# A change to a kernel

A Trainium2 kernel in Tile for eight cores. Each change is traced through the code before it is run; then its result is given, and at the end why.

## The inputs

From the reference program:

~~~python
kernel_name = 'mk_prb_d2_jaxref_r8_bf2dc6'
~~~

The reference program's inputs, by name, type and shape, before any split over the cores:

~~~text
L0_attn_x: bfloat16 [8, 512, 128]
L0_attn_W_in: bfloat16 [384, 128]
L0_attn_conv_w: bfloat16 [192, 1, 4]
L0_attn_conv_b: bfloat16 [192]
L0_attn_W_g: bfloat16 [384, 192]
L0_attn_b_g: bfloat16 [384]
L0_attn_forget_base: bfloat16 [192]
L0_attn_W_out: bfloat16 [128, 192]
L0_ffn_router_w: bfloat16 [128, 16]
L0_ffn_router_b: bfloat16 [16]
L0_ffn_w1: bfloat16 [16, 128, 256]
L0_ffn_b1: bfloat16 [16, 256]
L0_ffn_w2: bfloat16 [16, 256, 128]
L0_ffn_b2: bfloat16 [16, 128]
L1_attn_Wk: bfloat16 [128, 16]
L1_attn_Wv: bfloat16 [128, 16]
L1_attn_Wq: bfloat16 [8, 128, 16]
L1_attn_Wp: bfloat16 [128, 128]
L1_attn_bp: bfloat16 [128]
L1_ffn_Wg: bfloat16 [8, 128]
L1_ffn_W1: bfloat16 [8, 256, 128]
L1_ffn_b1: bfloat16 [8, 256]
L1_ffn_A1: bfloat16 [8, 16, 128]
L1_ffn_B1: bfloat16 [8, 256, 16]
L1_ffn_W2: bfloat16 [8, 128, 256]
L1_ffn_b2: bfloat16 [8, 128]
L1_ffn_A2: bfloat16 [8, 16, 256]
L1_ffn_B2: bfloat16 [8, 128, 16]
L1_ffn_W3: bfloat16 [8, 256, 128]
L1_ffn_b3: bfloat16 [8, 256]
L1_ffn_A3: bfloat16 [8, 16, 128]
L1_ffn_B3: bfloat16 [8, 256, 16]
~~~

## The kernel

This version passes the check below.

~~~python
import concourse.tile as tile
import concourse.bass as bass
from concourse import mybir
from concourse.masks import make_identity
from concourse.replica_groups import PhysicalAddress, get_dma_mask_from_physical, logical_to_physical_core_id
F32 = mybir.dt.float32
BF = mybir.dt.bfloat16
AF = mybir.ActivationFunctionType
ALU = mybir.AluOpType
AX = mybir.AxisListType
ALL8 = ("core_a", "core_b", "hbm")
def input_shard_spec():
    spec = {"L0_attn_x": (ALL8, None, None)}
    for n in ("W1", "A1", "B1", "W2", "A2", "B2", "W3", "A3", "B3"):
        spec["L1_ffn_" + n] = (ALL8, None, None)
    for n in ("b1", "b3"):
        spec["L1_ffn_" + n] = (ALL8, None)
    return spec
def kernel(tc, ins, outs):
    nc = tc.nc
    out = outs[0]
    with tc.tile_pool(name="const", bufs=1) as cp, \
         tc.tile_pool(name="work", bufs=2) as wp, \
         tc.tile_pool(name="ps", bufs=1, space=bass.MemoryType.PSUM) as pp:
        with tc.manual_schedule():
            body(tc, nc, ins, out, cp, wp, pp)
def body(tc, nc, ins, out, cp, wp, pp):
    PE, V, S, G, SY = nc.tensor, nc.vector, nc.scalar, nc.gpsimd, nc.sync
    def mm(o, l, r, start=False, stop=True):
        return PE.matmul(o, l, r, start=start, stop=stop, skip_group_check=True)
    cdram = nc.dram_tensor("c_scratch", [16, 512], BF)
    gdram = nc.dram_tensor("g_scratch", [8, 512], BF)
    def T(shape, dt, name, tag=None):
        return cp.tile(shape, dt, name=name, tag=tag or name)
    def mmps(shape=(128, 512), dt=F32, name="mm"):
        return pp.tile(list(shape), dt, name=name, tag="mm", bufs=3)
    def scps(name="sc"):
        return pp.tile([128, 2, 512], F32, name=name, tag="sc", bufs=2)
    I0 = lambda n: ins["L0_attn_" + n]
    F0 = lambda n: ins["L0_ffn_" + n]
    L = lambda n: ins["L1_ffn_" + n]
    flat = lambda a: a.rearrange("p a b -> p (a b)")
    tokn = lambda a: a.rearrange("p (q n) -> p n q", n=4)
    x_tok = T([128, 4, 128], BF, "x_tok")
    win_n = T([96, 4, 128], BF, "win_n")
    vcol = T([96, 2, 2], BF, "vcol")
    cw = T([96, 2, 4], BF, "cw")
    wg_n = T([96, 4, 192], BF, "wg_n")
    rw0 = T([128, 16], BF, "rw0")
    rb0 = T([128, 16], BF, "rb0")
    w1s = T([128, 16, 256], BF, "w1s")
    wbc = T([128, 16, 256], BF, "wbc")
    w2s = T([128, 16, 2, 128], BF, "w2s")
    wgT = T([97, 2, 384], BF, "wgT")
    wo_n = T([128, 192], BF, "wo_n")
    b2p = T([128, 128], BF, "b2p")
    ident = T([128, 128], BF, "ident")
    a13 = T([16, 2, 128], BF, "a13")
    bc13 = T([128, 2, 2], BF, "bc13")
    w1n = T([128, 2, 128], BF, "w1n")
    w3n = T([128, 2, 128], BF, "w3n")
    w2n = T([128, 256], BF, "w2n")
    a2 = T([16, 256], BF, "a2")
    b1n = T([128, 2, 16], BF, "b1n")
    b3n = T([128, 2, 16], BF, "b3n")
    b2n = T([128, 16], BF, "b2n")
    b2q = T([128, 128], BF, "b2q")
    wgn = T([8, 128], BF, "wgn")
    wqn = T([128, 8, 16], BF, "wqn")
    wkn = T([128, 16], BF, "wkn")
    wvn = T([128, 16], BF, "wvn")
    wpn = T([128, 128], BF, "wpn")
    SY.dma_start(out=x_tok[:], in_=I0("x")[0].rearrange("(p n) d -> p n d", n=4))
    S.dma_start(out=vcol[:, 0, :], in_=I0("forget_base").rearrange("(j p) -> p j", p=96))
    SY.dma_start(out=win_n[:], in_=I0("W_in").rearrange("(j p) d -> p j d", p=96))
    S.dma_start(out=cw[:], in_=I0("conv_w").rearrange("(j p) o k -> p j (o k)", p=96))
    SY.dma_start(out=rw0[:], in_=F0("router_w")[:, :])
    def ld_w1(e0, e1):
        SY.dma_start(out=w1s[1:128, e0:e1, :], in_=F0("w1")[e0:e1, 1:128].rearrange("e h i -> h e i"))
        SY.dma_start(out=wbc[1:128, e0:e1, :],
                     in_=F0("w1")[e0:e1, 0].rearrange("(o e) i -> o e i", o=1).to_broadcast([127, e1 - e0, 256]))
    def ld_w2(e0, e1):
        SY.dma_start(out=w2s[:, e0:e1], in_=F0("w2")[e0:e1].rearrange("e (p k) h -> p e k h", k=2))
    SY.dma_start(out=wg_n[:], in_=I0("W_g").rearrange("(j p) k -> p j k", p=96))
    SY.dma_start(out=w1s[0:1, :, :], in_=F0("b1").rearrange("(o e) i -> o e i", o=1))
    ld_w1(0, 2)
    SY.dma_start(out=rb0[:], in_=F0("router_b").rearrange("(o e) -> o e", o=1).to_broadcast([128, 16]))
    SY.dma_start(out=vcol[:, 1, :], in_=I0("conv_b").rearrange("(j p) -> p j", p=96))
    ld_w1(2, 6)
    SY.dma_start(out=wgT[96:97, 1, :], in_=I0("b_g").rearrange("(o c) -> o c", o=1))
    ld_w1(6, 11)
    SY.dma_start(out=wo_n[:], in_=I0("W_out")[:, :])
    ld_w1(11, 16)
    ld_w2(0, 5)
    ld_w2(5, 10)
    SY.dma_start(out=w2n[:], in_=L("W2")[0])
    SY.dma_start(out=a2[:], in_=L("A2")[0])
    SY.dma_start(out=b2n[:], in_=L("B2")[0])
    S.preload_act_table_set("natural_log_exp_and_others")
    make_identity(nc, ident[:])
    onep = T([128, 1], F32, "onep")
    rowsel = T([128, 2], F32, "rowsel")
    xnT = T([128, 516], BF, "xnT")
    xb0 = T([96, 512], BF, "xb0")
    xb1 = T([97, 512], BF, "xb1")
    w2f = T([128, 512], BF, "w2f")
    cT0 = T([128, 512], BF, "cT0")
    kone = T([128, 1], F32, "kone")
    jm = T([128, 4], F32, "jm")
    va = T([128, 4, 17], BF, "va")
    eps5 = T([128, 1], F32, "eps5")
    V.memset(eps5[:], 1e-5)
    V.memset(onep[:], 1.0 + 1e-6)
    V.memset(rowsel[:, 0:1], 1.0)
    V.memset(rowsel[:, 1:2], 0.0)
    V.memset(rowsel[0:1, 0:1], 0.0)
    V.memset(rowsel[0:1, 1:2], 1.0)
    V.memset(xnT[:, 0:4], 0.0)
    V.memset(flat(wbc[0:1, 0:6, :]).bitcast(F32), 0.0)
    V.memset(w2f[:].bitcast(F32), 0.0)
    V.tensor_reduce(jm[:], ident[:].rearrange("p (j r) -> p j r", r=32), axis=AX.X, op=ALU.add)
    V.tensor_reduce(kone[:], ident[:].rearrange("p (j r) -> p r j", r=32)[:, 16, :], axis=AX.X, op=ALU.add)
    V.memset(va[:], 1.0)
    jmb = T([128, 4], BF, "jmb")
    V.tensor_copy(jmb[:], jm[:])
    G.memset(cT0[:].bitcast(F32), 0.0)
    G.memset(xb1[96:97, :], 1.0)
    G.memset(b2p[:], 0.0)
    G.memset(b2q[:], 0.0)
    G.memset(flat(wbc[0:1, 6:16, :]).bitcast(F32), 0.0)
    def fill(n, w=512):
        t = mmps(name="fill")
        for i in range(n):
            mm(t[:, 0:w], ident[:], w2f[:, 0:w], start=True)
    warm = mmps(name="warm")
    for i in range(16):
        mm(warm[:, 0:128], ident[:], ident[:], start=True)
    class Router:
        def __init__(s, lg, E, topk, nm):
            s.lg, s.E, s.topk, s.nm = lg, E, topk, nm
            s.m8 = T([128, 4, 8], F32, "m8" + nm)
            s.ex = T([128, 4, E], F32, "ex" + nm)
            s.t2 = T([128, 4, E], F32, "t2" + nm)
            s.mk = T([128, 4, E], F32, "mk" + nm)
            s.dn = T([128, 4], F32, "dn" + nm)
            s.cb = T([128, 4, E], BF, "cbt" + nm)
        def bce(s, a):
            return a.to_broadcast([128, 4, s.E])
        def a0(s):
            for n in range(4):
                V.max(s.m8[:, n, :], s.lg[:, n, :])
            V.tensor_tensor(s.ex[:], s.lg[:], s.bce(s.m8[:, :, 0:1]), ALU.subtract)
        def a1(s):
            S.activation(s.ex[:], s.ex[:], AF.Tanh, scale=0.5)
            V.tensor_tensor(s.mk[:], s.lg[:], s.bce(s.m8[:, :, s.topk - 1:s.topk]), ALU.is_ge)
        def a1e(s):
            S.activation(s.ex[:], s.ex[:], AF.Exp)
            V.tensor_tensor(s.mk[:], s.lg[:], s.bce(s.m8[:, :, s.topk - 1:s.topk]), ALU.is_ge)
        def b(s):
            V.tensor_scalar(s.t2[:], s.ex[:], -1.0, 1.0, ALU.mult, ALU.add)
            V.reciprocal(s.t2[:], s.t2[:])
        def c0(s):
            V.scalar_tensor_tensor(s.ex[:], s.ex[:], 1.0, s.t2[:], ALU.add, ALU.mult)
            s.c0e()
        def c0e(s):
            V.tensor_tensor(s.ex[:], s.ex[:], s.mk[:], ALU.mult)
            V.tensor_reduce(s.dn[:], s.ex[:], axis=AX.X, op=ALU.add)
            V.reciprocal(s.dn[:], s.dn[:])
            V.tensor_tensor(s.cb[:], s.ex[:], s.bce(s.dn[:].rearrange("p (n o) -> p n o", o=1)), ALU.mult)
        def bcast(s, scratch, bc, e0, e1):
            src = scratch[e0:e1, :].rearrange("(o e) t -> o e t", o=1).to_broadcast([128, e1 - e0, 512])
            SY.dma_start(out=bc[:, e0:e1, :], in_=src)
    accY = pp.tile([128, 4, 128], F32, name="accY", tag="acc", bufs=1)
    xpT = T([128, 512], BF, "xpT")
    xr = xnT[:, 4:516]
    xrn = tokn(xr)
    diag = T([96, 2, 4, 96], BF, "diag")
    wgate = T([128, 2, 96], BF, "wgate")
    wconv = T([128, 2, 4, 96], BF, "wconv")
    sp = T([96, 4], F32, "sp")
    cal = T([96, 2], F32, "cal")
    cb96 = T([96, 2], F32, "cb96")
    lg0 = T([128, 4, 16], F32, "lg0")
    cb0 = T([128, 16, 512], BF, "cb0")
    r0 = Router(lg0, 16, 4, "r0")
    xbs = [xb0, xb1]
    hms = [wp.tile([128, 2, 512], BF, name="hm", tag="hm", bufs=16) for e in range(16)]
    hss = {}
    tfi = [T([96, 2, 512], F32, f"tfi{j}") for j in range(2)]
    us = [T([96, 512], BF, f"u{j}") for j in range(2)]
    tcs = [T([96, 512], F32, f"tc{j}") for j in range(2)]
    als = [T([96, 512], F32, f"al{j}") for j in range(2)]
    a2s = [T([96, 512], F32, f"a2t{j}") for j in range(2)]
    bes = [T([96, 512], BF, f"be{j}") for j in range(2)]
    hs_ = [T([96, 512], BF, f"h{j}") for j in range(2)]
    gt = T([96, 2, 512], BF, "gt")
    woT = T([96, 2, 128], BF, "woT")
    mine = T([128, 768], BF, "mine")
    wall = T([128, 8, 768], BF, "wall")
    bT = T([16, 640], BF, "bT")
    w13c = T([128, 2, 2, 128], BF, "w13c")
    a13c = T([16, 2, 128], BF, "a13c")
    wq4 = T([128, 2, 4, 32], BF, "wq4")
    wk4 = T([128, 4, 32], BF, "wk4")
    cmask = T([128, 128], BF, "cmask")
    cwide = T([128, 512], BF, "cwide")
    Mp = T([128, 4, 2, 128], BF, "Mp")
    gT = T([128, 512], BF, "gT")
    wgT1 = T([128, 8], BF, "wgT1")
    every = T([128, 2, 8, 256], BF, "every")
    x2T = T([128, 512], BF, "x2T")
    x2p = T([128, 512], BF, "x2p")
    ps = {}
    class Norm:
        def __init__(s, src, dst, dstp, nm):
            s.src, s.dst, s.dstp, s.nm = src, tokn(dst), tokn(dstp), nm
            s.st = [T([128, 2, 6], F32, f"st{nm}{h}") for h in range(2)]
            s.mv = [T([128, 2, 2], F32, f"mv{nm}{h}") for h in range(2)]
            s.rs = [T([128, 2], F32, f"rs{nm}{h}") for h in range(2)]
            s.xn = [T([128, 2, 128], BF, f"xn{nm}{h}") for h in range(2)]
            s.pt = {}
        def stats(s, h):
            for n in range(2):
                V.bn_stats(s.st[h][:, n, :], s.src[:, 2 * h + n, :])
            for n in range(2):
                V.bn_aggr(s.mv[h][:, n, :], s.st[h][:, n, :])
        def rstd(s, h):
            S.activation(s.rs[h][:], s.mv[h][:, :, 1], AF.Ln, bias=eps5[:, 0:1])
            S.activation(s.rs[h][:], s.rs[h][:], AF.Exp, scale=-0.5)
        def apply(s, h):
            for n in range(2):
                V.tensor_scalar(s.xn[h][:, n, :], s.src[:, 2 * h + n, :], s.mv[h][:, n, 0:1], s.rs[h][:, n:n + 1],
                                ALU.subtract, ALU.mult)
        def turn(s, h):
            s.pt[h] = mmps(shape=(128, 256), dt=BF, name="pt" + s.nm)
            for n in range(2):
                PE.transpose(s.pt[h][:, n * 128:(n + 1) * 128], s.xn[h][:, n, :], ident[:])
        def out(s, h, act):
            evac(S if act else V, s.dst[:, 2 * h:2 * h + 2, :], s.pt[h][:].rearrange("p (n q) -> p n q", n=2))
        def outp(s, h):
            V.tensor_scalar(s.dstp[:, 2 * h:2 * h + 2, :], s.pt[h][:].rearrange("p (n q) -> p n q", n=2),
                            rowsel[:, 0:1], rowsel[:, 1:2], ALU.mult, ALU.add)
    n0 = Norm(x_tok, xr, xpT[:], "0")
    n1 = Norm(accY, x2T[:], x2p[:], "1")
    def evac(eng, o, i):
        if eng is S:
            S.activation(o, i, AF.Copy)
        else:
            V.tensor_copy(o, i)
    def F(n):
        for i in range(n):
            mm(accY[:, 0, :], ident[:], w2f[:, 0:128])
    def SP_():
        S.activation(sp[:, 0:2], vcol[:, 0, :], AF.Abs)
        S.activation(sp[:, 0:2], sp[:, 0:2], AF.Exp, scale=-1.0)
        S.activation(sp[:, 0:2], sp[:, 0:2], AF.Ln, bias=1.0)
    def cal_():
        V.tensor_scalar(sp[:, 2:4], vcol[:, 0, :], 0.0, None, ALU.max)
        V.tensor_tensor(sp[:, 0:2], sp[:, 0:2], sp[:, 2:4], ALU.add)
        V.tensor_scalar(cal[:], sp[:, 0:2], -4.0, None, ALU.mult)
        V.tensor_copy(cb96[:], vcol[:, 1, :])
    def table(name):
        return lambda: S.preload_act_table_set(name)
    def res():
        mm(flat(accY[:]), ident[:], flat(x_tok[:]), start=True)
    def diag_(j):
        V.tensor_tensor(diag[:, j],
                        ident[0:96, 0:96].rearrange("p (o c) -> p o c", o=1).to_broadcast([96, 4, 96]),
                        cw[:, j].rearrange("p (k o) -> p k o", o=1).to_broadcast([96, 4, 96]), ALU.mult)
    def pd():
        for i, n in enumerate(("1", "3")):
            G.dma_start(out=(w1n, w3n)[i][:], in_=L("W" + n)[0].rearrange("(p k) d -> p k d", k=2))
            G.dma_start(out=(b1n, b3n)[i][:], in_=L("B" + n)[0].rearrange("(p k) r -> p k r", k=2))
            G.dma_start(out=bc13[:, i, :], in_=L("b" + n)[0].rearrange("(p k) -> p k", k=2))
            G.dma_start(out=a13[:, i, :], in_=L("A" + n)[0])
    def pg():
        p = ps["g"] = mmps(name="pg")
        for j in range(2):
            mm(p[:, j * 96:(j + 1) * 96], win_n[:, j, :], ident[0:96, 0:96], start=(j == 0))
    def wga():
        V.tensor_copy(flat(wgate[:]), ps["g"][:, 0:192])
    def pc():
        p = ps["c"] = scps(name="pc")
        for j in range(2):
            mm(p[:, j, 0:384], win_n[:, 2 + j, :], flat(diag[:, j]), start=True)
    def wcv():
        evac(S, wconv[:].rearrange("p j k c -> p j (k c)"), ps["c"][:, :, 0:384])
    def plg0():
        p = ps["lg"] = mmps(name="plg")
        for n in range(4):
            mm(p[:, n * 16:(n + 1) * 16], xrn[:, n, :], rw0[:], start=(n == 0))
    def lg():
        V.tensor_tensor(lg0[:], ps["lg"][:, 0:64].rearrange("p (n e) -> p n e", n=4),
                        rb0[:].rearrange("p (o e) -> p o e", o=1).to_broadcast([128, 4, 16]), ALU.add)
    def rT0():
        p = ps["rT"] = mmps(dt=BF, name="pcT0")
        for n in range(4):
            PE.transpose(p[0:16, n * 128:(n + 1) * 128], r0.cb[:, n, :], ident[:])
    def cTc():
        V.tensor_copy(tokn(cT0[0:16, :]), ps["rT"][0:16, :].rearrange("p (n q) -> p n q", n=4))
        SY.dma_start(out=cdram[:, :], in_=cT0[0:16, :])
        SY.dma_start(out=b2p[0:16, :], in_=F0("b2")[:, :])
        SY.dma_start(out=wqn[:], in_=ins["L1_attn_Wq"].rearrange("q c d -> c q d"))
        SY.dma_start(out=wkn[:], in_=ins["L1_attn_Wk"][:, :])
        SY.dma_start(out=wgn[:], in_=L("Wg")[:, :])
        r0.bcast(cdram, cb0, 0, 2)
        r0.bcast(cdram, cb0, 2, 6)
        ld_w2(10, 16)
        r0.bcast(cdram, cb0, 6, 11)
        r0.bcast(cdram, cb0, 11, 16)
        SY.dma_start(out=wvn[:], in_=ins["L1_attn_Wv"][:, :])
        SY.dma_start(out=wpn[:], in_=ins["L1_attn_Wp"][:, :])
        SY.dma_start(out=b2q[0:8, :], in_=L("b2")[:, :])
        SY.dma_start(out=b2q[8:9, :], in_=ins["L1_attn_bp"].rearrange("(o c) -> o c", o=1))
    def px(j):
        p = ps["x", j] = mmps(name="px")
        for k in range(4):
            mm(p[0:96, :], wconv[:, j, k, :], xnT[:, 1 + k:1 + k + 512], start=(k == 0))
    def xb(j):
        if j in (0, 1):
            V.tensor_scalar(xbs[j][0:96, :], ps["x", j][0:96, :], cb96[:, j:j + 1], None, ALU.add)
        else:
            S.activation(xbs[j][0:96, :], ps["x", j][0:96, :], AF.Identity, bias=cb96[:, j:j + 1])
    def pw(kb):
        p = ps["w", kb] = mmps(name="pw")
        for g in range(4):
            mm(p[0:96, g * 96:(g + 1) * 96], wg_n[:, g, kb * 96:(kb + 1) * 96], ident[0:96, 0:96], start=(g == 0))
    def wg(kb):
        evac(V if kb in (1,) else S, wgT[0:96, kb, :], ps["w", kb][0:96, 0:384])
    def ga(j):
        p = ps["f", j] = scps(name="pfi")
        for i in range(2):
            mm(p[0:96, i, :], wgT[0:96, 0, i * 192 + j * 96:i * 192 + (j + 1) * 96], xb0[:], start=True)
            mm(p[0:96, i, :], wgT[0:97, 1, i * 192 + j * 96:i * 192 + (j + 1) * 96], xb1[:])
    def TF(j):
        S.activation(tfi[j][:], ps["f", j][0:96], AF.Tanh, scale=0.5)
    def u(j):
        V.scalar_tensor_tensor(us[j][:], tfi[j][:, 1, :], 1.0, xbs[j][0:96, :], ALU.add, ALU.mult)
    def tc_(j):
        G.tensor_scalar(tcs[j][:], tfi[j][:, 0, :], 1.0, cal[:, j:j + 1], ALU.add, ALU.mult)
    def pgt():
        p = ps["gt"] = scps(name="pgt")
        for j in range(2):
            mm(p[0:96, j, :], wgate[:, j, :], xr, start=True)
    def GT():
        S.activation(gt[:], ps["gt"][0:96], AF.Gelu)
    def w1(e):
        (V if e in (0, 1) else G).tensor_tensor(w1s[:, e, :], w1s[:, e, :], wbc[:, e, :], ALU.subtract)
    def H(e):
        p = ps["h", e] = scps(name="ph")
        for k in range(2):
            mm(p[:, k, :], w1s[:, e, k::2], xpT[:], start=True)
    def GE(e):
        S.activation(hms[e][:], ps["h", e][:], AF.Gelu)
    def s_(e, k):
        (G if (e, k) in ((2, 1), (3, 1), (5, 1), (6, 1), (8, 1), (9, 1), (10, 1), (12, 1), (13, 1)) else V).tensor_tensor(hms[e][:, k, :], hms[e][:, k, :], cb0[:, e, :], ALU.mult)
    def acc(h, src, w):
        for n in (2 * h, 2 * h + 1):
            mm(accY[:, n, :], src[:, n, :], w)
    def o_(e, k, h):
        acc(h, tokn(hms[e][:, k, :]), w2s[:, e, k, :])
    def AL(j):
        S.activation(als[j][:], tcs[j][:], AF.Exp)
    def A2(j):
        V.tensor_tensor(a2s[j][:], als[j][:], als[j][:], ALU.mult)
    def LN(j):
        S.activation(a2s[j][:], a2s[j][:], AF.Ln, bias=onep[0:96, 0:1], scale=-1.0)
    def BE(j):
        S.activation(bes[j][:], a2s[j][:], AF.Exp, scale=0.5)
    def SU(j):
        V.tensor_tensor(us[j][:], us[j][:], bes[j][:], ALU.mult)
    def SC(j):
        V.tensor_tensor_scan(hs_[j][:], als[j][:], us[j][:], 0.0, ALU.mult, ALU.add)
    def SG(j):
        V.tensor_tensor(hs_[j][:], hs_[j][:], gt[:, j, :], ALU.mult)
    def SO(j, h):
        acc(h, tokn(hs_[j][:]), woT[:, j, :])
    def b2(h):
        acc(h, tokn(cT0[:]), b2p[:])
    def pb():
        p = ps["b"] = mmps(name="pbt")
        for i, bn in enumerate((b1n, b3n)):
            for k in range(2):
                mm(p[0:16, i * 256 + k * 128:i * 256 + (k + 1) * 128], bn[:, k, :], ident[:], start=(i == 0 and k == 0))
    def bt():
        evac(V, bT[:, 0:512], ps["b"][0:16, :])
    def pb2():
        p = ps["b2"] = mmps(name="pbt2")
        mm(p[0:16, 0:128], b2n[:], ident[:], start=True)
    def bt2():
        V.tensor_copy(bT[:, 512:640], ps["b2"][0:16, 0:128])
    def po():
        p = ps["po"] = mmps(name="po")
        for kb in range(2):
            mm(p[0:96, kb * 128:(kb + 1) * 128], wo_n[:, kb * 96:(kb + 1) * 96], ident[:], start=(kb == 0))
    def wo():
        V.tensor_scalar(flat(woT[:]), ps["po"][0:96, 0:256], 0.5, None, ALU.mult)
    def wc():
        for i, wn in enumerate((w1n, w3n)):
            V.tensor_tensor(w13c[:, i], wn[:], wn[:, :, 0:1].to_broadcast([128, 2, 128]), ALU.subtract)
            V.tensor_copy(w13c[:, i, :, 0], bc13[:, i, :])
    def ac():
        V.tensor_tensor(a13c[:], a13[:], a13[:, :, 0:1].to_broadcast([16, 2, 128]), ALU.subtract)
    def p13():
        p = ps["13"] = mmps(name="pw13")
        for i in range(2):
            for k in range(2):
                mm(p[:, i * 256 + k * 128:i * 256 + (k + 1) * 128], w13c[:, i, k, :], ident[:],
                   start=(i == 0 and k == 0))
            mm(p[:, i * 256:(i + 1) * 256], a13c[:, i, :], bT[:, i * 256:(i + 1) * 256])
    def mi():
        V.tensor_copy(mine[:, 0:512], ps["13"][:])
    def p2():
        p = ps["2"] = mmps(name="pw2")
        for k in range(2):
            o = p[:, k * 128:(k + 1) * 128]
            mm(o, w2n[:, k::2], ident[:], start=(k == 0))
            mm(o, a2[:, k::2], bT[:, 512:640])
    def mi2():
        V.tensor_copy(mine[:, 512:768], ps["2"][:, 0:256])
    def c1():
        G.memset(wq4[:], 0.0)
        G.memset(wk4[:], 0.0)
        G.memset(cmask[:], 0.0)
        G.affine_select(out=cmask[:], in_=cmask[:], compare_op=ALU.is_ge, fill=-30000.0, base=0,
                        pattern=[[-1, 128]], channel_multiplier=1)
        G.memset(cwide[:], 0.0)
        G.affine_select(out=cwide[:, 384:512], in_=cwide[:, 384:512], compare_op=ALU.is_ge, fill=-30000.0, base=0,
                        pattern=[[-1, 128]], channel_multiplier=1)
        G.memset(Mp[:].rearrange("p a b c -> p (a b c)").bitcast(F32), 0.0)
        G.memset(gT[:].bitcast(F32), 0.0)
        G.memset(gT[0:9, :], 1.0)
    def c2():
        G.tensor_copy(wq4[:, :, :, 0:16], wqn[:].rearrange("c (g j) d -> c g j d", g=2))
        G.tensor_copy(wk4[:, :, 0:16], wkn[:].rearrange("c (o d) -> c o d", o=1).to_broadcast([128, 4, 16]))
    def zero():
        G.memset(every[:].rearrange("p a b c -> p (a b c)").bitcast(F32), 0.0)
    def pz():
        p = ps["z"] = mmps(name="pz")
        mm(p[:, 0:8], wgn[:], ident[0:8, 0:8], start=True)
    def wt():
        V.tensor_copy(wgT1[:], ps["z"][:, 0:8])
    order = """
        BN_1 res zero SP BN_0 F_3 pg RS_1 diag_0 RS_0 diag_1 pd TG AP_1 F_11 pc AP_0 TP_1 wga pw_0 w1_0 wcv TP_0
        xp_1 xp_0 CP_1 cal CP_0 F_7 H_0 w1_1 wg_0 plg pgt GE_0 lg ra px_0 w1_3 GT H_1 w1_4 xb_0 rt H_3 w1_2 GE_1
        rb px_1 w1_6 GE_3 rc w1_8 H_6 c1 po H_8 GE_6 wo rT xb_1 GE_8 H_2 cTc pw_1 GE_2 H_4 wg_1 w1_13 GE_4 F_3
        ga_0 w1_14 ac wc w1_9 ga_1 TF_0 w1_7 w1_5 pb2 pb TF_1 u_0 H_7 tc_0 bt pz b2_1 b2_0 GE_7 c2 H_5 wt s_1_1
        w1_10 s_1_0 GE_5 o_1_1_0 o_1_1_1 s_0_1 tc_1 H_13 u_1 o_0_1_0 w1_12 o_1_0_1 TLN H_9 s_2_0 s_4_1 s_5_1
        o_2_0_0 o_2_0_1 s_4_0 o_0_1_1 o_4_1_0 s_3_0 o_1_0_0 o_4_0_1 AL_1 o_4_0_0 s_5_0 o_4_1_1 s_3_1 o_3_0_0
        s_0_0 o_5_1_1 AL_0 o_5_0_0 o_3_0_1 A2_1 o_5_1_0 o_0_0_0 o_0_0_1 o_5_0_1 A2_0 s_2_1 LN_1 o_3_1_0 o_3_1_1
        s_8_0 LN_0 s_7_0 s_6_1 F_6 o_8_0_0 o_8_0_1 bt2 o_2_1_0 BE_1 s_7_1 o_2_1_1 p2 s_6_0 BE_0 SU_1 o_7_1_0
        w1_11 o_7_0_0 mi2 o_7_1_1 TLG o_6_0_0 o_6_1_0 SC_1 s_8_1 o_7_0_1 o_6_1_1 p13 SU_0 GE_13 w1_15 o_6_0_1
        o_8_1_1 SG_1 o_8_1_0 mi SO_1_0 GE_9 SO_1_1 s_13_1 H_15 s_13_0 SC_0 o_13_0_0 GE_15 o_13_0_1 H_12 trig
        s_9_1 o_13_1_1 s_9_0 o_13_1_0 GE_12 H_14 s_15_0 s_15_1 o_9_0_1 o_15_0_0 GE_14 SG_0 o_9_1_0 o_9_1_1
        s_12_1 H_10 s_12_0 SO_0_0 o_12_0_1 GE_10 s_14_1 SO_0_1 H_11 s_14_0 o_12_1_0 o_14_1_1 GE_11 o_14_0_0
        s_10_0 s_10_1 o_14_1_0 o_12_1_1 o_9_0_0 o_15_0_1 o_10_0_0 o_10_0_1 o_15_1_0 TL2 s_11_1 o_14_0_1 o_12_0_0
        o_15_1_1 s_11_0 o_10_1_1 o_11_1_1 o_11_1_0 o_10_1_0 o_11_0_1 o_11_0_0 B2_0 B2_1 R2_0 A3_0 R2_1 A3_1
        fill_3 T3_0 X3_0 fill_1 T3_1 C3_0 X3_1 C3_1
    """
    with tc.collective(replica_groups=[list(range(8))], shared_outs=[wall[:]], sems=1) as cc:
        (recv,) = cc.sems
        def trig():
            cc.remote_dma_broadcast_einops(wall[:], mine[:], remote_sem=recv, repeat="R p f -> S p R f")
        steps = dict(F=F, SP=SP_, TG=table("gelu_and_others"), TL2=table("natural_log_exp_and_others"), TLN=table("natural_log_exp_and_others"),
                     TLG=table("gelu_and_others"), TS=table("silu_and_others"), BN=n0.stats, RS=n0.rstd,
                     AP=n0.apply, TP=n0.turn, CP=lambda h: n0.out(h, h in (0, 1)), xp=n0.outp, B2=n1.stats,
                     R2=n1.rstd, A3=n1.apply, T3=n1.turn, C3=lambda h: n1.out(h, True), X3=n1.outp, res=res, diag=diag_, pg=pg,
                     wga=wga, pc=pc, wcv=wcv, plg=plg0, lg=lg, ra=r0.a0, rt=r0.a1, rb=r0.b, rc=r0.c0, rT=rT0, cTc=cTc,
                     px=px, xb=xb, pw=pw, wg=wg, cal=cal_, pd=pd, ga=ga, TF=TF, u=u, tc=tc_, pgt=pgt, GT=GT, w1=w1, H=H, GE=GE,
                     s=s_, o=o_, AL=AL, A2=A2, LN=LN, BE=BE, SU=SU, SC=SC, SG=SG, SO=SO, b2=b2, pb=pb, bt=bt, pb2=pb2,
                     bt2=bt2, po=po, wo=wo, wc=wc, ac=ac, p13=p13, mi=mi, p2=p2, mi2=mi2, trig=trig, c1=c1, c2=c2,
                     zero=zero, pz=pz, wt=wt, fill=fill)
        for step in order.split():
            name, *args = step.split("_")
            steps[name](*map(int, args))
        cc.wait_inc(recv, 16, acquire=[wall[:]])
    x2n = tokn(x2T[:])
    lg1 = T([128, 4, 8], F32, "lg1")
    Q4 = T([128, 2, 512], BF, "Q4")
    Q4a = T([128, 2, 512], BF, "Q4a")
    K4 = T([128, 512], BF, "K4")
    Kj = T([128, 4, 512], BF, "Kj")
    gb = T([128, 8, 512], BF, "gb", "wbc")
    xg = T([128, 8, 512], BF, "xg", "w1s")
    OT = T([128, 512], BF, "OT")
    Pts = {tb: T([128, 4 * (tb + 1) * 256], BF, f"Pt{tb}") for tb in range(4)}
    s1m = [wp.tile([128, 2, 512], BF, name=f"s1_{e}", tag="hm", bufs=16) for e in range(8)]
    gga = T([128, 8, 2, 512], BF, "gga", "cb0")
    gg = [gga[:, e] for e in range(8)]
    hc = {}
    gTn, OTn = tokn(gT[:]), tokn(OT[:])
    r1 = Router(lg1, 8, 2, "r1")
    fins = [T([128, 2, 128], BF, f"fin{i}") for i in range(2)]
    scale = 128.0 ** -0.5
    units = [(3, ((g, j),)) for g in range(2) for j in range(4)]
    units += [(2, ((g, j),)) for g in range(2) for j in range(4)]
    units += [(1, ((0, j), (1, j))) for j in range(4)]
    units += [(0, tuple((g, j) for j in range(4))) for g in range(2)]
    def plg():
        p = ps["lg"] = mmps(name="plg1")
        for n in range(4):
            mm(p[:, n * 8:(n + 1) * 8], x2n[:, n, :], wgT1[:], start=(n == 0))
    def lgc():
        V.tensor_copy(flat(lg1[:]), ps["lg"][:, 0:32])
    def pk():
        p = ps["k"] = mmps(name="pk")
        mm(p[:], wk4[:].rearrange("p a b -> p (a b)"), x2T[:], start=True)
    def K4_():
        S.activation(K4[:], ps["k"][:], AF.Identity, bias=kone[:, 0:1])
    def pq():
        p = ps["q"] = scps(name="pq")
        for g in range(2):
            mm(p[:, g, :], wq4[:, g].rearrange("p a b -> p (a b)"), x2T[:], start=True)
    def Q4_(i):
        if i == 0:
            S.activation(Q4[:], ps["q"][:], AF.Copy)
        elif i == 1:
            S.activation(Q4[:, 0, :], ps["q"][:, 0, :], AF.Copy)
        else:
            V.tensor_copy(Q4[:, 1, :], ps["q"][:, 1, :])
    def pvv():
        p = ps["v"] = mmps(name="pvv")
        for sb in range(4):
            mm(p[:, sb * 16:(sb + 1) * 16], x2T[:, sb * 128:(sb + 1) * 128], wvn[:], start=(sb == 0))
    def va_():
        V.tensor_copy(va[:, :, 0:16], ps["v"][:, 0:64].rearrange("p (a b) -> p a b", a=4))
    def rT():
        p = ps["rT"] = mmps(dt=BF, name="pcT1")
        for n in range(4):
            PE.transpose(p[0:8, n * 128:(n + 1) * 128], r1.cb[:, n, :], ident[:])
    def gTc():
        V.tensor_copy(tokn(gT[0:8, :]), ps["rT"][0:8, :].rearrange("p (n q) -> p n q", n=4))
        SY.dma_start(out=gdram[:, :], in_=gT[0:8, :])
        for e0, e1 in ((0, 2), (2, 5), (5, 8)):
            r1.bcast(gdram, gb, e0, e1)
    NORM2 = 60.0 / scale
    qsq = T([128, 2, 512], BF, "qsq")
    ksq = T([128, 512], BF, "ksq")
    nind = T([128, 36], BF, "nind")
    nflag = T([1, 1], mybir.dt.int32, "nflag")
    def QS():
        G.tensor_tensor(qsq[:], Q4[:], Q4[:], ALU.mult)
    def KS():
        G.tensor_tensor(ksq[:], K4[:], K4[:], ALU.mult)
    def NM():
        p = ps["nm"] = mmps(name="pnm")
        for g in range(2):
            for b in range(4):
                c = (g * 4 + b) * 4
                mm(p[:, c:c + 4], qsq[:, g, b * 128:(b + 1) * 128], jmb[:], start=(c == 0))
        for b in range(4):
            mm(p[:, 32 + b:33 + b], ksq[:, b * 128:(b + 1) * 128], jmb[:, 0:1])
    def NR():
        V.tensor_scalar(nind[:], ps["nm"][:, 0:36], NORM2, 1.0, ALU.is_le, ALU.not_equal)
    def NT():
        p = ps["nt"] = mmps(name="pnt")
        mm(p[0:1, 0:36], va[:, 0, 16:17], nind[:], start=True)
    def NF():
        V.tensor_reduce(nflag[:], ps["nt"][0:1, 0:36], axis=AX.X, op=ALU.max)
    def FBK():
        ET = mybir.EngineType
        val = nc.values_load(nflag[0:1, 0:1], engines=[ET.PE, ET.DVE, ET.Activation, ET.Pool], min_val=0,
                             max_val=128, skip_runtime_bounds_check_because="a count of at most 128 rows")
        with tc.If(val > 0):
            S.preload_act_table_set("exp_and_others")
            for j in range(4):
                V.tensor_scalar(Kj[:, j, :], K4[:], jm[:, j:j + 1], None, ALU.mult)
            for u in range(len(units)):
                UP(u)
                UD(u)
            for tb in range(4):
                QP(tb)
                QD(tb)
                parts = s2n[tb]
                for i in range(parts):
                    S2(tb, i, Q4a)
                    EX(tb, i)
                    if s2view(tb, i)[2] == tb + 1:
                        for q in range(2):
                            AF_(tb, i, q)
                PV(tb)
                OD(tb)
                PT(tb)
                OC(tb)
            S.preload_act_table_set("silu_and_others")
    def H1(e):
        p = ps["h1", e] = scps(name="p1")
        for k in range(2):
            mm(p[:, k, :], wall[:, e, k * 128:(k + 1) * 128], x2p[:], start=True)
    def SI(e):
        S.activation(s1m[e][:], ps["h1", e][:], AF.Silu)
    def TL():
        S.preload_act_table_set("silu_and_others")
    def UP(u):
        tb, heads = units[u]
        w = (tb + 1) * 128
        p = ps["u", u] = mmps(name="s1")
        if len(heads) == 1:
            g, j = heads[0]
            mm(p[:, 0:w], Q4[:, g, tb * 128:w], Kj[:, j, 0:w], start=True)
            return
        p3 = p[:, 0:len(heads) * w].rearrange("p (h w) -> p h w", w=w)
        mm(p3[:, :, tb * 128:w], ident[:],
           cmask[:].rearrange("p (o c) -> p o c", o=1).to_broadcast([128, len(heads), 128]), start=True)
        for i, (g, j) in enumerate(heads):
            mm(p[:, i * w:(i + 1) * w], Q4[:, g, tb * 128:w], Kj[:, j, 0:w])
    def UD(u):
        tb, heads = units[u]
        w = (tb + 1) * 128
        p = ps["u", u]
        g, j = heads[0]
        if len(heads) == 1:
            trash = wp.tile([128, 512], BF, name="trash", tag="trash", bufs=2)
            V.tensor_tensor_reduce(trash[:, 0:w], p[:, 0:w], cwide[:, 384 - tb * 128:512], -1.0, 60000.0,
                                   ALU.add, ALU.min, Mp[:, tb, g, 32 * j + 16:32 * j + 17])
            return
        o = Mp[:, tb, g, 16::32] if len(heads) == 4 else Mp[:, tb, g:g + len(heads), 32 * j + 16]
        V.tensor_reduce(o, p[:, 0:len(heads) * w].rearrange("p (h w) -> p h w", w=w), axis=AX.X, op=ALU.max,
                        negate=True)
    def QP(tb):
        p = ps["m", tb] = mmps(name="pm")
        for g in range(2):
            mm(p[:, g * 128:(g + 1) * 128], Mp[:, tb, g, :], ident[:], start=(g == 0))
    def QD(tb):
        ts = slice(tb * 128, (tb + 1) * 128)
        V.tensor_tensor(Q4a[:, :, ts], Q4[:, :, ts], ps["m", tb][:, 0:256].rearrange("p (g t) -> p g t", g=2),
                        ALU.add)
    s2n = (2, 2, 4, 4)
    def s2view(tb, i):
        if tb == 3:
            return 2 * (i // 2), 2 * (i % 2), 2 * (i % 2) + 2
        if tb == 2:
            return 2 * (i % 2), 0 if i < 2 else 2, 2 if i < 2 else 3
        return 2 * i, 0, tb + 1
    def S2(tb, i, qt=Q4):
        ts = slice(tb * 128, (tb + 1) * 128)
        p = ps["s2", tb, i] = scps(name="s2")
        j0, s0, s1 = s2view(tb, i)
        for b in range(s1 - s0):
            for q in range(2):
                r = slice(32 * (j0 + q), 32 * (j0 + q) + 32)
                mm(p[:, q, b * 256:(b + 1) * 256], K4[r, (s0 + b) * 128:(s0 + b + 1) * 128], qt[r, :, ts],
                   start=(b == 0))
    def EX(tb, i):
        p = ps["s2", tb, i]
        j0, s0, s1 = s2view(tb, i)
        w = (s1 - s0) * 256
        S.activation(Pts[tb][:].rearrange("p (j c) -> p j c", j=4)[:, j0:j0 + 2, s0 * 256:s1 * 256], p[:, :, 0:w],
                     AF.Exp, scale=scale)
    def AF_(tb, i, q):
        j = s2view(tb, i)[0] + q
        r = Pts[tb][:].rearrange("p (j s h t) -> p j s h t", j=4, s=tb + 1, h=2)[:, j, tb]
        G.affine_select(out=r, in_=r, compare_op=ALU.is_ge, fill=0.0, base=0,
                        pattern=[[0, 2], [1, 128]], channel_multiplier=-1)
    def PV(tb):
        Pt = Pts[tb][:].rearrange("p (j s g t) -> p j s g t", j=4, s=tb + 1, g=2)
        p = ps["o", tb] = mmps(name="pO")
        for h in range(8):
            g, j = divmod(h, 4)
            for sb in range(tb + 1):
                mm(p[:, h * 17:(h + 1) * 17], Pt[:, j, sb, g, :], va[:, sb, :], start=(h == 0 and sb == 0))
    recs = [T([128, 8, 1], F32, f"rec{tb}") for tb in range(4)]
    On = [T([128, 8, 16], BF, f"On{tb}") for tb in range(4)]
    def OD(tb):
        pOv = ps["o", tb][:, 0:136].rearrange("p (h c) -> p h c", h=8)
        V.reciprocal(recs[tb][:], pOv[:, :, 16:17])
        V.tensor_tensor(On[tb][:], pOv[:, :, 0:16], recs[tb][:].to_broadcast([128, 8, 16]), ALU.mult)
    def PT(tb):
        p = ps["ot", tb] = mmps(dt=BF, name="pot")
        PE.transpose(p[:, 0:128], On[tb][:].rearrange("p a b -> p (a b)"), ident[:])
    def OC(tb):
        V.tensor_copy(OT[:, tb * 128:(tb + 1) * 128], ps["ot", tb][:, 0:128])
    def GB(e):
        p = ps["gb", e] = mmps(name="pgb")
        mm(p[:], ident[0:8, e:e + 1].to_broadcast([8, 128]), gT[0:8, :], start=True)
    def XG(e):
        if e in (0, 1, 2, 3):
            V.tensor_tensor(xg[:, e, :], x2p[:], ps["gb", e][:], ALU.mult)
        else:
            (G if e in (5, 6) else V).tensor_tensor(xg[:, e, :], x2p[:], gb[:, e, :], ALU.mult)
    def HP(e, k):
        p = ps["h3", e, k] = mmps(name="p3")
        mm(p[:], wall[:, e, 256 + k * 128:256 + (k + 1) * 128], xg[:, e, :], start=True)
    def HV(e, k):
        if e not in hc:
            hc[e] = wp.tile([128, 2, 512], BF, name="hc", tag="hs", bufs=6)
        V.tensor_copy(hc[e][:, k, :], ps["h3", e, k][:])
    def GM(e, k):
        (G if e in (5, 6) else V).tensor_tensor(gg[e][:, k, :], gg[e][:, k, :], gb[:, e, :], ALU.mult)
    def HA(e):
        p = ps["h3", e] = scps(name="p3a")
        for k in range(2):
            mm(p[:, k, :], wall[:, e, 256 + k * 128:256 + (k + 1) * 128], xg[:, e, :], start=True)
    def HC(e):
        hc[e] = wp.tile([128, 2, 512], BF, name="hc", tag="hs", bufs=6)
        S.activation(hc[e][:], ps["h3", e][:], AF.Copy)
    def GG(e, k):
        if e in hc:
            (G if e in (2, 3) else V).tensor_tensor(gg[e][:, k, :], hc[e][:, k, :], s1m[e][:, k, :], ALU.mult)
        else:
            V.tensor_tensor(gg[e][:, k, :], ps["h3", e, k][:], s1m[e][:, k, :], ALU.mult)
    def HO(e, k, h):
        acc(h, tokn(gg[e][:, k, :]), wall[:, e, 512 + k * 128:512 + (k + 1) * 128])
    def WP(h):
        acc(h, OTn, wpn[:])
    def BQ(h):
        acc(h, gTn, b2q[:])
    def FA():
        S.activation(fins[0][:], accY[:, 0:2, :], AF.Copy)
    def FB():
        V.tensor_copy(fins[1][:], accY[:, 2:4, :])
    steps = dict(plg=plg, lgc=lgc, pk=pk, K4=K4_, pq=pq, Q4=Q4_, pvv=pvv, va=va_, ra=r1.a0, rt=r1.a1e,
                 rc0=r1.c0e, rT=rT, gTc=gTc, H1=H1, SI=SI, TL=TL, QS=QS, KS=KS, NM=NM, NR=NR, NT=NT, NF=NF, FBK=FBK,
                 S2=S2, EX=EX, AF=AF_, PV=PV, OD=OD, PT=PT, OC=OC, GB=GB, XG=XG, HP=HP, HV=HV, GM=GM, HA=HA, HC=HC,
                 GG=GG, HO=HO, WP=WP, BQ=BQ, FA=FA, FB=FB)
    order = """
        pk pq K4 plg pvv Q4_0 lgc va KS ra rt S2_0_1 S2_1_1 QS rc0 EX_0_1 EX_1_1 S2_3_3 rT EX_3_3 gTc S2_3_1
        AF_1_1_0 GB_3 EX_3_1 AF_1_1_1 S2_3_2 XG_3 AF_3_3_0 GB_2 BQ_1 AF_0_1_1 GB_1 EX_3_2 XG_2 S2_3_0
        AF_3_1_1 NM AF_0_1_0 XG_1 BQ_0 EX_3_0 AF_3_1_0 HP_2_0 S2_2_0 NR AF_3_3_1 HP_1_0 HV_2_0 HP_1_1 EX_2_0
        S2_1_0 HV_1_0 PV_3 EX_1_0 HV_1_1 S2_2_2 HP_3_0 OD_3 NT EX_2_2 HV_3_0 AF_1_0_0 S2_2_3 HP_2_1 EX_2_3
        AF_1_0_1 S2_2_1 NF HV_2_1 AF_2_2_1 PT_3 GB_0 EX_2_1 AF_2_3_0 S2_0_0 OC_3 AF_2_2_0 PV_1 XG_0 AF_2_3_1
        HP_3_1 EX_0_0 OD_1 XG_6 H1_0 TL HV_3_1 HP_0_1 HP_0_0 HV_0_1 H1_5 XG_5 PV_2 HV_0_0 SI_0 HP_6_0 XG_7
        AF_0_0_1 HP_5_1 OD_2 AF_0_0_0 SI_5 H1_6 GG_0_1 GG_0_0 HP_5_0 SI_6 HO_0_1_1 XG_4 H1_3 GG_5_1 HO_0_1_0
        HO_0_0_0 SI_3 HO_0_0_1 GG_5_0 H1_7 HO_5_1_1 GG_6_0 HO_5_1_0 SI_7 HO_5_0_0 GG_3_0 H1_1 HO_6_0_0
        HO_6_0_1 SI_1 PV_0 PT_2 PT_1 GG_3_1 H1_2 OD_0 OC_2 HO_3_0_1 HO_5_0_1 OC_1 SI_2 PT_0 H1_4 GG_1_1 OC_0
        HP_6_1 GG_1_0 SI_4 HP_7_1 GG_2_1 GG_6_1 HO_1_1_0 HO_1_0_0 HP_4_0 HO_1_0_1 GG_7_1 HO_3_1_1 HO_6_1_1
        HO_6_1_0 GG_2_0 HP_4_1 GG_4_0 HO_2_1_0 HO_7_1_0 HO_7_1_1 HO_2_1_1 GG_4_1 FBK WP_0 HO_4_0_1 HO_4_0_0
        HP_7_0 HO_2_0_0 HO_4_1_0 GG_7_0 HO_4_1_1 HO_2_0_1 HO_3_0_0 WP_1 HO_1_1_1 HO_3_1_0 HO_7_0_1 HO_7_0_0
        FA FB
    """
    with tc.collective(replica_groups=[list(range(8))], shared_outs=[every[:]], sems=2) as cc:
        for step in order.split():
            name, *args = step.split("_")
            steps[name](*map(int, args))
        fl = [f[:].rearrange("p a b -> p (a b)") for f in fins]
        for arm in tc.SwitchCoreId([mybir.EngineType.Pool]):
            rank = arm.logical % 8
            phys = [logical_to_physical_core_id(arm.logical - rank + r, arm.node_id_4, trn_type="TRN2")
                    for r in range(8)]
            masks = [get_dma_mask_from_physical(phys[r], phys[0]) for r in range(8)]
            if rank == 0:
                cc.wait_entry_barrier(synchronizes=[every[:]])
                for i in range(2):
                    G.tensor_copy(every[:, i, 0, :], fl[i])
                for i in range(2):
                    cc.wait_inc(cc.sems[i], sum(bin(m).count("1") for m in masks[1:]), acquire=[every[:, i]])
            else:
                pa = PhysicalAddress.from_phys(phys[0], node_id=arm.node_id_4)
                for i in range(2):
                    cc.remote_dma(every[:, i, rank], fl[i], remote_sem=cc.sems[i], pid=pa.pnc,
                                  routing_id=pa.rid, dma_engine_mask=masks[rank])
    ov = out.rearrange("r (p i n) d -> i p r (n d)", i=2, n=2)
    for i in range(2):
        SY.dma_start(out=ov[i], in_=every[:, i])
~~~

## The check

Each version is built for the chip and then run in the instruction-level simulator with its race detector on. The run must end, and the outputs must be finite and agree with the reference within bounds. A version can fail by a data race, a semaphore race, a deadlock, NaN or inf, wrong values, a read of memory that it has not written, or a refusal by the build. The simulator fills memory that was never written with NaN and refuses most reads of bytes that still belong to an earlier tile. Tile gives a tile its slot at its first write; tiles of one tag take their slots in the order in which the code first writes them, while other ready work may be reordered; a deadlock over slots is found when the kernel is built. The race detector takes semaphore waits and drains, with what follows from them, as order. Queue order serves between TensorE's matmuls and transposes, except in the row-tile case below; on another engine it does not order a compute instruction's write after an earlier compute instruction's read, whatever the distance. It also counts as data races, when nothing orders them, two engines on one PSUM bank and 32-partition quadrant, reads included; two matmuls from different row tiles of one tiling mode into one bank and quadrant; and two Pool instructions in which different Q7 cores both read or both write the same 16 partitions, the cores being counted from each operand's start partition. A wait on an engine's compute instruction covers its earlier compute instructions. Most reads of SBUF or PSUM bytes last written under another tensor's name are refused, padding included.

## Change 1, to the kernel above

~~~diff
--- before.py
+++ after.py
@@ -455,7 +455,7 @@
         s_12_1 H_10 s_12_0 SO_0_0 o_12_0_1 GE_10 s_14_1 SO_0_1 H_11 s_14_0 o_12_1_0 o_14_1_1 GE_11 o_14_0_0
         s_10_0 s_10_1 o_14_1_0 o_12_1_1 o_9_0_0 o_15_0_1 o_10_0_0 o_10_0_1 o_15_1_0 TL2 s_11_1 o_14_0_1 o_12_0_0
         o_15_1_1 s_11_0 o_10_1_1 o_11_1_1 o_11_1_0 o_10_1_0 o_11_0_1 o_11_0_0 B2_0 B2_1 R2_0 A3_0 R2_1 A3_1
-        fill_3 T3_0 X3_0 fill_1 T3_1 C3_0 X3_1 C3_1
+        fill_3 T3_0 C3_0 F_2 T3_1 C3_1 F_3
     """
     with tc.collective(replica_groups=[list(range(8))], shared_outs=[wall[:]], sems=1) as cc:
         (recv,) = cc.sems
@@ -505,6 +505,8 @@
     def pk():
         p = ps["k"] = mmps(name="pk")
         mm(p[:], wk4[:].rearrange("p a b -> p (a b)"), x2T[:], start=True)
+    def x2p_():
+        V.tensor_scalar(x2p[:], x2T[:], rowsel[:, 0:1], rowsel[:, 1:2], ALU.mult, ALU.add)
     def K4_():
         S.activation(K4[:], ps["k"][:], AF.Identity, bias=kone[:, 0:1])
     def pq():
@@ -674,10 +676,10 @@
         p = ps["gb", e] = mmps(name="pgb")
         mm(p[:], ident[0:8, e:e + 1].to_broadcast([8, 128]), gT[0:8, :], start=True)
     def XG(e):
-        if e in (0, 1, 2, 3):
+        if e in (0, 1):
             V.tensor_tensor(xg[:, e, :], x2p[:], ps["gb", e][:], ALU.mult)
         else:
-            (G if e in (5, 6) else V).tensor_tensor(xg[:, e, :], x2p[:], gb[:, e, :], ALU.mult)
+            (G if e in (3, 4, 6) else V).tensor_tensor(xg[:, e, :], x2p[:], gb[:, e, :], ALU.mult)
     def HP(e, k):
         p = ps["h3", e, k] = mmps(name="p3")
         mm(p[:], wall[:, e, 256 + k * 128:256 + (k + 1) * 128], xg[:, e, :], start=True)
@@ -686,7 +688,7 @@
             hc[e] = wp.tile([128, 2, 512], BF, name="hc", tag="hs", bufs=6)
         V.tensor_copy(hc[e][:, k, :], ps["h3", e, k][:])
     def GM(e, k):
-        (G if e in (5, 6) else V).tensor_tensor(gg[e][:, k, :], gg[e][:, k, :], gb[:, e, :], ALU.mult)
+        (G if e in (3, 4, 6) else V).tensor_tensor(gg[e][:, k, :], gg[e][:, k, :], gb[:, e, :], ALU.mult)
     def HA(e):
         p = ps["h3", e] = scps(name="p3a")
         for k in range(2):
@@ -709,24 +711,24 @@
         S.activation(fins[0][:], accY[:, 0:2, :], AF.Copy)
     def FB():
         V.tensor_copy(fins[1][:], accY[:, 2:4, :])
-    steps = dict(plg=plg, lgc=lgc, pk=pk, K4=K4_, pq=pq, Q4=Q4_, pvv=pvv, va=va_, ra=r1.a0, rt=r1.a1e,
+    steps = dict(F=F, x2p=x2p_, plg=plg, lgc=lgc, pk=pk, K4=K4_, pq=pq, Q4=Q4_, pvv=pvv, va=va_, ra=r1.a0, rt=r1.a1e,
                  rc0=r1.c0e, rT=rT, gTc=gTc, H1=H1, SI=SI, TL=TL, QS=QS, KS=KS, NM=NM, NR=NR, NT=NT, NF=NF, FBK=FBK,
                  S2=S2, EX=EX, AF=AF_, PV=PV, OD=OD, PT=PT, OC=OC, GB=GB, XG=XG, HP=HP, HV=HV, GM=GM, HA=HA, HC=HC,
                  GG=GG, HO=HO, WP=WP, BQ=BQ, FA=FA, FB=FB)
     order = """
-        pk pq K4 plg pvv Q4_0 lgc va KS ra rt S2_0_1 S2_1_1 QS rc0 EX_0_1 EX_1_1 S2_3_3 rT EX_3_3 gTc S2_3_1
-        AF_1_1_0 GB_3 EX_3_1 AF_1_1_1 S2_3_2 XG_3 AF_3_3_0 GB_2 BQ_1 AF_0_1_1 GB_1 EX_3_2 XG_2 S2_3_0
-        AF_3_1_1 NM AF_0_1_0 XG_1 BQ_0 EX_3_0 AF_3_1_0 HP_2_0 S2_2_0 NR AF_3_3_1 HP_1_0 HV_2_0 HP_1_1 EX_2_0
-        S2_1_0 HV_1_0 PV_3 EX_1_0 HV_1_1 S2_2_2 HP_3_0 OD_3 NT EX_2_2 HV_3_0 AF_1_0_0 S2_2_3 HP_2_1 EX_2_3
-        AF_1_0_1 S2_2_1 NF HV_2_1 AF_2_2_1 PT_3 GB_0 EX_2_1 AF_2_3_0 S2_0_0 OC_3 AF_2_2_0 PV_1 XG_0 AF_2_3_1
-        HP_3_1 EX_0_0 OD_1 XG_6 H1_0 TL HV_3_1 HP_0_1 HP_0_0 HV_0_1 H1_5 XG_5 PV_2 HV_0_0 SI_0 HP_6_0 XG_7
-        AF_0_0_1 HP_5_1 OD_2 AF_0_0_0 SI_5 H1_6 GG_0_1 GG_0_0 HP_5_0 SI_6 HO_0_1_1 XG_4 H1_3 GG_5_1 HO_0_1_0
-        HO_0_0_0 SI_3 HO_0_0_1 GG_5_0 H1_7 HO_5_1_1 GG_6_0 HO_5_1_0 SI_7 HO_5_0_0 GG_3_0 H1_1 HO_6_0_0
-        HO_6_0_1 SI_1 PV_0 PT_2 PT_1 GG_3_1 H1_2 OD_0 OC_2 HO_3_0_1 HO_5_0_1 OC_1 SI_2 PT_0 H1_4 GG_1_1 OC_0
-        HP_6_1 GG_1_0 SI_4 HP_7_1 GG_2_1 GG_6_1 HO_1_1_0 HO_1_0_0 HP_4_0 HO_1_0_1 GG_7_1 HO_3_1_1 HO_6_1_1
-        HO_6_1_0 GG_2_0 HP_4_1 GG_4_0 HO_2_1_0 HO_7_1_0 HO_7_1_1 HO_2_1_1 GG_4_1 FBK WP_0 HO_4_0_1 HO_4_0_0
-        HP_7_0 HO_2_0_0 HO_4_1_0 GG_7_0 HO_4_1_1 HO_2_0_1 HO_3_0_0 WP_1 HO_1_1_1 HO_3_1_0 HO_7_0_1 HO_7_0_0
-        FA FB
+        x2p pk pq K4 plg pvv Q4_0 lgc va KS ra rt F_12 S2_0_0 S2_1_1 QS rc0 EX_0_0 EX_1_1 F_6 S2_2_2 rT
+        EX_2_2 gTc F_3 S2_2_3 EX_2_3 AF_0_0_0 F_2 S2_1_0 NM AF_1_1_0 EX_1_0 GB_1 AF_2_3_0 NR S2_3_2 AF_2_3_1
+        XG_1 BQ_0 NT GB_0 EX_3_2 AF_2_2_0 S2_2_0 NF AF_1_0_0 XG_0 HP_1_1 AF_1_0_1 HP_1_0 EX_2_0 HV_1_1
+        AF_1_1_1 BQ_1 S2_2_1 AF_2_2_1 HP_0_1 HV_1_0 AF_0_0_1 EX_2_1 HP_0_0 S2_3_3 HV_0_1 PV_1 EX_3_3 HV_0_0
+        S2_3_1 PV_2 OD_1 EX_3_1 S2_3_0 AF_3_3_1 OD_2 PT_1 AF_3_3_0 XG_2 XG_3 EX_3_0 F_4 PT_2 S2_0_1 OC_1
+        OC_2 HP_2_1 HP_2_0 EX_0_1 HV_2_1 H1_0 AF_3_1_0 AF_3_1_1 TL HV_2_0 HP_3_1 AF_0_1_0 HP_3_0 HV_3_1 H1_1
+        XG_6 PV_3 HV_3_0 SI_0 XG_4 XG_7 HP_6_0 OD_3 HP_6_1 SI_1 H1_6 GG_0_1 AF_0_1_1 GG_0_0 HP_7_0 SI_6
+        HO_0_1_0 XG_5 H1_3 GG_1_1 HO_0_0_0 GG_1_0 HO_0_0_1 SI_3 HO_1_1_0 GG_6_1 H1_2 HO_1_0_0 GG_6_0
+        HO_1_0_1 SI_2 HO_6_1_0 GG_3_1 H1_7 HO_6_0_0 PT_3 PV_0 SI_7 OC_3 HO_6_0_1 HO_0_1_1 GG_2_1 OD_0
+        HO_6_1_1 HO_3_1_1 HO_3_1_0 H1_5 GG_7_0 H1_4 GG_2_0 SI_5 PT_0 HO_7_0_0 HP_7_1 OC_0 HO_7_0_1 SI_4
+        HP_5_1 GG_7_1 GG_3_0 HO_2_0_1 HO_2_0_0 HP_4_0 GG_5_1 HO_7_1_1 HO_7_1_0 GG_4_0 FBK HP_4_1 HO_5_1_0
+        HO_3_0_0 HO_3_0_1 GG_4_1 HP_5_0 WP_1 WP_0 HO_4_0_1 HO_4_0_0 GG_5_0 HO_5_1_1 HO_2_1_1 HO_4_1_0
+        HO_4_1_1 HO_2_1_0 HO_1_1_1 HO_5_0_1 HO_5_0_0 FA FB
     """
     with tc.collective(replica_groups=[list(range(8))], shared_outs=[every[:]], sems=2) as cc:
         for step in order.split():
~~~

### Trace

1. Hunks in order.
   - (a) The first order string ends `fill_3 T3_0 C3_0 F_2 T3_1 C3_1 F_3`. `X3_0`, `X3_1` and `fill_1` go. Zero matmuls `F` into `accY` come in.
   - (b) New `x2p_`: a Vector `tensor_scalar` from `x2T` to `x2p`.
   - (c) `XG` reads PSUM `ps["gb", e]` only for e in (0, 1). Other experts read `gb`, with e 3, 4, 6 on Pool.
   - (d) `GM` changes engines.
   - (e) `steps` gains `F` and `x2p`.
   - (f) The second order is rewritten: tags "mm" (3 slots), "sc" (2 slots), "hs" (6), plus `accY`.

2. Hunk (a), `F`. It runs `mm(accY[:, 0, :], ident[:], w2f[:, 0:128])` with start False. Could this damage the residual that `accY` carries? `w2f` is zeroed by `V.memset(w2f[:].bitcast(F32), 0.0)`: 512 bf16 elements are 256 fp32, the whole tile, and nothing writes it again. `res` opened the bank with start=True over all 512 columns, so every has_written bit is set. The Trainium skill's PSUM page says a matmul without the first flag adds where the bit is set. The sum gains 0 and the value stands.

3. `F_2` writes `accY` after `B2_*` and `A3_*`, Vector reads of the same bank. Is that an unordered pair? Both name the tile `accY`, with the reads earlier in code, so Tile puts a semaphore on the write after the read. The `F` calls inside the second phase (12, 6, 3, 2, 4) have only TensorE neighbours on that bank until `FA` and `FB`, which come last. `FA` on Scalar and `FB` on Vector touch one bank; both are accesses of one tile, and Tile serializes same-bank accesses of two engines within a tensor.

4. Removal of `X3`. Who writes `x2p` now, and is it before every read? Readers are `XG`, through `x2p[:]`, and `H1`. The new order starts with `x2p`, ahead of all of them. Its source `x2T` is written by `C3_0` and `C3_1`, both in the first order, each covering half of the tokens: `s.dst[:, 2*h:2*h+2, :]` for h = 0, 1 gives n = 0..3, all 512 columns. Value: partition 0 gets 0·x + 1 = 1, other partitions x·1 + 0, the same formula as `outp` on data already bf16 in PSUM. Two fp32 [128, 1] pointer scalars of one dtype, all operands in SBUF at partition 0: legal.
   The name `x2p` has no underscore, so `split("_")` yields it intact.

5. Hunk (c). `GB_3` and `GB_2` are absent from the new order; are their PSUM tiles still read? `XG_2` and `XG_3` now take the `else` arm and read `gb[:, 2]` and `gb[:, 3]`, filled by the broadcasts (0,2), (2,5), (5,8) inside `gTc`. `gTc` precedes them. `GB_1` precedes `XG_1`, and `GB_0` precedes `XG_0`. Pool gets `XG_3`, `XG_4`, `XG_6`: operands `xg`, `x2p`, `gb` are all SBUF. Pool operands start at partition 0, so the cores keep their own 16 partitions. `GM` is not in the order.

6. "mm" slots, three. Is any fourth allocation placed before the read of the tile three back?
   - Start: pk1, plg2, pvv3, rT4 (pk read by `K4`), NM5 (plg read by `lgc`), GB_1 6 (pvv read by `va`), NT7 (rT read by `gTc`), GB_0 8 (NM read by `NR`).
   - HP_1_1 9 needs `XG_1`, HP_1_0 10 needs `NF`, HP_0_1 11 needs `XG_0`, HP_0_0 12 needs `HV_1_1`, PV_1 13 needs `HV_1_0`, PV_2 14 needs `HV_0_1`: all earlier.
   - Middle: PT_1 needs `HV_0_0`; PT_2 needs `OD_1`; HP_2_1 needs `OD_2`; HP_2_0 needs `OC_1`; HP_3_1 needs `OC_2`; HP_3_0 needs `HV_2_1`; PV_3 needs `HV_2_0`; HP_6_0 needs `HV_3_1`; HP_6_1 needs `HV_3_0`; HP_7_0 needs `OD_3`. All hold.
   - End: PT_3 needs `GG_6_0`, PV_0 needs `GG_6_1`, PT_0 needs `GG_7_0`, HP_7_1 needs `OC_3`, HP_5_1 needs `OD_0`, HP_4_0 needs `OC_0`. All precede. Before `FBK` the last three tiles are read by `GG_7_1`, `GG_5_1`, `GG_4_0`, the last of them directly before `FBK`. No "mm" tile is live at the conditional block, and `HP_4_1`, `HP_5_0` come after it.

7. "sc" slots, two. pq, S2_0_0, S2_1_1 (after `Q4_0`), S2_2_2 (after `EX_0_0`), S2_2_3 (after `EX_1_1`), S2_1_0 (after `EX_2_2`), S2_3_2 (after `EX_2_3`), and so on to S2_0_1 (after `EX_3_1`), H1_0 (after `EX_3_0`), H1_1 (after `EX_0_1`). Then H1_6, 3, 2, 7, 5, 4 follow `SI_0`, `SI_1`, `SI_6`, `SI_3`, `SI_2`, `SI_7`. The cycle is free of blocks, and at `FBK` both slots have been read by `SI_5` and `SI_4`.

8. Row tiles in `S2`: q picks both the row group 32·(j0+q) and the bank `p[:, q, ...]`, so one bank of one tile sees one row tile. A slot's next user waits on `EX`, so no two row tiles meet unordered. `F` uses the full array on another bank.

9. Attention completeness. Twelve `S2` and twelve `EX` appear: 2, 2, 4, 4 per block. Masks needed: 0_0, 0_1, 1_0, 1_1, 2_2, 2_3, 3_1, 3_3, each with q = 0, 1, sixteen in all, and all are present. Is any `PV` ahead of its mask? The last before `PV_1` is `AF_1_1_1`, before `PV_2` it is `AF_2_2_1`, before `PV_3` it is `AF_3_1_1`, before `PV_0` it is `AF_0_1_1`. Each stands earlier, and each `AF` follows its `EX`. `OD`, `PT`, `OC` follow in order, and all `OC` precede `FBK` and `WP`.

10. Activation tables: `TL` (silu) follows `EX_0_1`, the last exponential, and precedes `SI_0`; `FBK` restores silu afterwards.

11. FFN completeness. Sixteen `HP`, sixteen `GG`, and 32 `HO`, four for each expert. Is any `HO` ahead of its `GG`? Tight ones: `HO_6_0_0` follows `GG_6_0`, `HO_3_0_0` follows `GG_3_0`, `HO_4_1_0` follows `GG_4_1`, `HO_5_0_1` follows `GG_5_0`. `SI_2` precedes `GG_2_1`, `SI_5` precedes `GG_5_1`. `XG_4` and `XG_5` precede their `HP`. `BQ_0`, `BQ_1`, `WP_0`, `WP_1` each occur once. `HV` covers experts 0 to 3, so `hc` takes four of six slots; Pool `GG_2`, `GG_3` read SBUF `hc` and `s1m`.

12. Weighing: no fault found. The riskiest new access is the `x2p` write from `x2T`, closed by `C3_0`/`C3_1` covering all columns and by `x2p` heading the order. Next is `F` on `accY`, closed by the zero memset of `w2f`. The forecast is a pass; the remaining doubt lies in the long reordering.

Verdict before the run: it passes the check (chance of passing: 92 in 100).

### Result

The version passed the check.

## Why change 1 passed

A near version deadlocked:

~~~text
concourse.bass_interp.DeadlockException: Deadlock detected!
Tile s1_1269 (needed by I-1263, BassTileConditionalBlock from kernel.py::566) is waiting for a slot of tag 'mm' of pool 'ps' (bufs=3); only 1 of that tag's slots is held (by p3_1253), but this control-flow block can't start until as many are free as its body uses.
If the tiles on a line above must be live at the same time, raise bufs= for their tag or give some of them another tag.
Core 0, ins I-1568, InstMatmult from kernel.py::30 deadlocked waiting for instruction I-1396, InstTensorCopy from kernel.py::674 to complete in instruction I-1568
[cut]
~~~

From that version to this one:

~~~diff
--- before.py
+++ after.py
@@ -727,6 +727,6 @@
         HO_1_0_1 SI_2 HO_6_1_0 GG_3_1 H1_7 HO_6_0_0 PT_3 PV_0 SI_7 OC_3 HO_6_0_1 HO_0_1_1 GG_2_1 OD_0
         HO_6_1_1 HO_3_1_1 HO_3_1_0 H1_5 GG_7_0 H1_4 GG_2_0 SI_5 PT_0 HO_7_0_0 HP_7_1 OC_0 HO_7_0_1 SI_4
-        HP_5_1 GG_7_1 GG_3_0 FBK WP_1 HO_2_0_1 HO_2_0_0 HP_4_0 GG_5_1 HO_7_1_1 HO_7_1_0 WP_0 GG_4_0 HP_4_1
-        HO_5_1_0 HO_3_0_0 HO_3_0_1 GG_4_1 HP_5_0 HO_4_0_1 HO_4_0_0 GG_5_0 HO_5_1_1 HO_2_1_1 HO_4_1_0
+        HP_5_1 GG_7_1 GG_3_0 HO_2_0_1 HO_2_0_0 HP_4_0 GG_5_1 HO_7_1_1 HO_7_1_0 GG_4_0 FBK HP_4_1 HO_5_1_0
+        HO_3_0_0 HO_3_0_1 GG_4_1 HP_5_0 WP_1 WP_0 HO_4_0_1 HO_4_0_0 GG_5_0 HO_5_1_1 HO_2_1_1 HO_4_1_0
         HO_4_1_1 HO_2_1_0 HO_1_1_1 HO_5_0_1 HO_5_0_0 FA FB
     """
~~~

The riskiest place is `FBK`. Its body takes "mm" tiles through `UP`, `QP`, `PV` and `PT`, and that tag has `bufs=3`. The rule comes from the message: a control-flow block "can't start until as many are free as its body uses". In the near version two of the three slots were free and the block still could not start, so its body needs all three. So an "mm" tile that is still unread, and whose reader stands after the block, stops it.

In the passing order the last three "mm" tiles before `FBK` are those of `HP_7_1`, `HP_5_1` and `HP_4_0`. Their readers `GG_7_1`, `GG_5_1` and `GG_4_0` all stand earlier, `GG_4_0` directly before `FBK`. `HP_4_1` and `HP_5_0` come after the block, so all three slots can be free.

The near version has `HP_5_1 GG_7_1 GG_3_0 FBK` and places `GG_5_1` behind the block. There `PT_0` has been read by `OC_0` and `HP_7_1` by `GG_7_1`, so one tile is left. The message agrees: one slot held, "by p3_1253". It names no expert, but "p3" is the name that `HP` gives its tiles, and `HP_5_1` is the only `HP` before `FBK` there whose reader stands behind it, so this is its tile. The block waits for the slot, and its reader stands behind the block. For the near version the deadlock exception is the only outcome shown; no chip run of either version is shown.

The trace in hindsight. The forecast was right. Step 6 decided it, with "No "mm" tile is live at the conditional block": recounting all 32 "mm" tiles from `pk` to `HP_5_0` outside the body of `FBK`, each from `rT` on takes the slot of a tile whose reader stands earlier. Steps 7, 9 and 11 recount correctly: 12 `S2`, 16 masks, 16 `HP`, 16 `GG` and 32 `HO`. The run settles the doubt in step 12 about the long reordering, for the simulator only. No step rested on left-out lines.

To carry over. When a reordered schedule moves work around a conditional block, list the tiles of each tag the block's body uses that are live at its start. Where `tc.manual_schedule()` fixes the order, as here, each that the body itself does not use must have its last access before the block if the body needs every slot of that tag.
